# A change to a kernel

A Trainium2 kernel in raw Bass. Each change is traced through the code before it is run; then its result is given, and at the end why.

## The inputs

The reference program's inputs, by name, type and shape:

~~~text
x: float32 [16, 128, 256]
ctx_2048: float32 [16, 128, 256]
L0_attn_wq: float32 [256, 256]
L0_attn_wk: float32 [256, 256]
L0_attn_wv: float32 [256, 256]
L0_attn_wo: float32 [256, 256]
L0_attn_inv_freq: float32 [8]
L0_xattn_time_decay: float32 [256]
L0_xattn_time_first: float32 [256]
L0_ffn_w1: float32 [704, 256]
L0_ffn_w2: float32 [704, 256]
L0_ffn_w3: float32 [256, 704]
~~~

## The kernel

This version passes the check below. Parts that the changes do not touch are left out, as marked.

~~~python
from contextlib import ExitStack
import concourse.bass as bass
from concourse import mybir
ALU = mybir.AluOpType
ACT = mybir.ActivationFunctionType
AX = mybir.AxisListType
F32 = mybir.dt.float32
BF16 = mybir.dt.bfloat16
P = 128
TILES = 16
C = 256
HALVES = C // P
HEADS = 16
HD = C // HEADS
HH = HD // 2
PAD = 32
QUADS = P // PAD
BT = 4
BLK = BT * HEADS
MASK_ROWS = HD + BT
HIDDEN = 704
FH = HIDDEN // 2
FCH = 6
TP1 = P + 1
EPS = 1e-5
FLOOR = 1e-5
QMAX = 127.0
MAGIC = 12582912.0
NEG_BIG = -1e30
U_CUT = 60.0
SCALE = 1.0 / HD ** 0.5
TWO_PI_A = 6.28125
TWO_PI_B = 0.0019350051879882812
TWO_PI_C = 3.019916050561733e-07
INV_TWO_PI = 0.15915494309189535
PI_BELOW = 3.1415925
DEPTH = 4
STEPS = TILES + DEPTH
class Tile:
    def __init__(self, t):
        self.t = t
        self.pair, self.slot = divmod(t, 2)
def wait(eng, sem, count):
    if count <= 0:
        return
    eng.wait_ge(sem, count)
def run_steps(step):
    for s in range(STEPS):
        step(lambda d: Tile(s - d) if 0 <= s - d < TILES else None)
def on(tile, stage, *which):
    if tile is not None:
        stage(tile, *which)
class Due:
    def __init__(self):
        self.begun = set()
    def __call__(self, what, tile):
        if tile is None or what in self.begun:
            return False
        self.begun.add(what)
        return True
def decoder_layer(nc, x_in, xT_in, ctxT_in, wqkv_in, wo_in, w1_in, w2_in, w3_in,
                  freq_in, decay_in, first_in, ident_in, pads_in, pos_in, out):
    with ExitStack() as ctx:
        def sb(name, shape, dt=F32):
            return ctx.enter_context(nc.sbuf_tensor(name, shape, dt))
        def ps(name, shape):
            return ctx.enter_context(nc.psum_tensor(name, shape, F32))
        def sem(name):
            return ctx.enter_context(nc.semaphore(name))
        wqkv = sb("wqkv", [P, HALVES, 3 * C])
# ... lines 71 to 81 left out
        ones = sb("ones", [P, P])
        ident = sb("ident", [P, P])
        neg_eye = sb("neg_eye", [P, 2, BLK], BF16)
        pads = sb("pads", [P, 3, HD])
        pos = sb("pos", [P, 1])
        freq = sb("freq", [P, HH])
        ang = sb("ang", [P, HH])
        turns = sb("turns", [P, HH])
        sin_t = sb("sin_t", [P, HH])
        cos_t = sb("cos_t", [P, HH])
        sin_half = sb("sin_half", [P, HH])
        decay = sb("decay", [P, HALVES])
        rate = sb("rate", [P, HALVES])
        w_step = sb("w_step", [P, HALVES])
        u_past = sb("u_past", [P, HALVES])
# ... lines 97 to 103 left out
        xT = [sb(f"xT{i}", [P, HALVES, P]) for i in range(2)]
        x_res = [sb(f"x_res{i}", [P, C]) for i in range(2)]
        ctxT = [sb(f"ctxT{i}", [P, HALVES, P]) for i in range(2)]
        qk_cos = sb("qk_cos", [P, 2 * HEADS, 2, HH])
        qk_sin = sb("qk_sin", [P, 2 * HEADS, 2, HH])
        qk_rot = sb("qk_rot", [P, 2 * HEADS, PAD])
        v_pad = sb("v_pad", [P, HEADS, PAD])
        qkD = [sb(f"qkD{i}", [P, 2, PAD * HEADS]) for i in range(2)]
        vD = sb("vD", [P, PAD * HEADS])
        v_blk = [sb(f"v_blk{i}", [P, 4, QUADS, PAD]) for i in range(2)]
        quad_max = sb("quad_max", [P, 16, 2])
        row_max = sb("row_max", [P, 16])
        max_hi = sb("max_hi", [P, 16], BF16)
        max_lo = sb("max_lo", [P, 16], BF16)
        probs = sb("probs", [P, 2, 512])
        o_tok = sb("o_tok", [P, HEADS, PAD])
# ... lines 120 to 153 left out
        s_out = sb("s_out", [P, 1])
        hq32 = sb("hq32", [P, FCH * P])
        hqT = sb("hqT", [P, FCH, P], BF16)
        ps_qk = ps("ps_qk", [P, 512])
        ps_vt = ps("ps_vt", [P, 512])
        ps_v = ps_vt[:, 0:C]
        ps_s = ps("ps_s", [P, 2, 512])
        ps_o = ps("ps_o", [P, 512])
        ps_aT = ps_wo = ps_o[:, 0:C]
# ... lines 163 to 165 left out
        ps_b = ps("ps_b", [P, 512])
        ld_rope = sem("ld_rope")
        ld_wqkv = [sem(f"ld_wqkv{h}") for h in range(HALVES)]
        ld_masks = sem("ld_masks")
        ld_wo = sem("ld_wo")
        ld_wkv = sem("ld_wkv")
        ld_ffn = sem("ld_ffn")
        ld_xT = [sem(f"ld_xT{i}") for i in range(2)]
        ld_x = [sem(f"ld_x{i}") for i in range(2)]
        ld_ctx = [sem(f"ld_ctx{i}") for i in range(2)]
        stored = sem("stored")
        consts = sem("consts")
        dve_consts = sem("dve_consts")
        w3_cleared = sem("w3_cleared")
        angle = sem("angle")
        sines = sem("sines")
        rope_ready = sem("rope_ready")
# ... lines 183 to 188 left out
        w_rounded = sem("w_rounded")
        w_cut = sem("w_cut")
        ffn_ready = sem("ffn_ready")
        qk_projected = sem("qk_projected")
        v_projected = sem("v_projected")
        rope_products = sem("rope_products")
        rotated = sem("rotated")
        v_copied = sem("v_copied")
        qk_dmajor = sem("qk_dmajor")
        v_dmajor = sem("v_dmajor")
        v_blocked = sem("v_blocked")
        v_blocks = sem("v_blocks")
        scores = sem("scores")
        scored = [sem(f"scored{i}") for i in range(2)]
        weighed = sem("weighed")
# ... lines 204 to 209 left out
        heads_out = sem("heads_out")
# ... lines 211 to 257 left out
        down_done = sem("down_done")
        weight_pairs = [(w12_raw[:, :, 0, :], w12[:, :, 0, :]), (w12_raw[:, :, 1, :], w12[:, :, 1, :]),
                        (w3_raw[:], w3[:])]
        N_CONST = 9
        block = ctx.enter_context(nc.Block())
        @block.sync
        def _(sp):
            def load_xT(k):
                wait(sp, v_projected, k.t - 1)
                sp.dma_start(xT[k.slot][:], xT_in[k.t:k.t + 1].rearrange("o p h n -> (o p) h n")
                             ).then_inc(ld_xT[k.slot], 16)
            def load_ctx(k):
                wait(sp, ctx_past, k.t - 1)
                wait(sp, ctx_now, k.t - 1)
                sp.dma_start(ctxT[k.slot][:], ctxT_in[k.t:k.t + 1].rearrange("o p h n -> (o p) h n")
                             ).then_inc(ld_ctx[k.slot], 16)
            def load_x(k):
                wait(sp, res_done[0], k.t - 1)
                sp.dma_start(x_res[k.slot][:], x_in[k.t:k.t + 1].rearrange("o p c -> (o p) c")
                             ).then_inc(ld_x[k.slot], 16)
            def store(k):
                wait(sp, out_ready, k.t + 1)
                sp.dma_start(out[k.t:k.t + 1].rearrange("o p c -> (o p) c"), y_out[:]
                             ).then_inc(stored, 16)
            load_xT(Tile(0))
            for h in range(HALVES):
                sp.dma_start(wqkv[:, h, :], wqkv_in[h * P:(h + 1) * P, :]).then_inc(ld_wqkv[h], 16)
            sp.dma_start(ident[:], ident_in).then_inc(ld_masks, 16)
            sp.dma_start(wo[:], wo_in.rearrange("(h p) n -> p h n", p=P)).then_inc(ld_wo, 16)
            def load_ffn_weights():
                for i, w in enumerate((w1_in, w2_in)):
                    sp.dma_start(w12_raw[:, :, i, :], w.rearrange("(h p) n -> p h n", p=P)).then_inc(ld_ffn, 16)
                full = HIDDEN // P
                sp.wait_ge(w3_cleared, 1)
                sp.dma_start(w3_raw[:, 0:full, :],
                             w3_in[0:full * P, :].rearrange("(k p) n -> p k n", p=P)).then_inc(ld_ffn, 16)
                sp.dma_start(w3_raw[0:HIDDEN - full * P, full, :], w3_in[full * P:HIDDEN, :]).then_inc(ld_ffn, 16)
            due = Due()
            def step(at):
                if due("FFN weights", at(1)):
                    load_ffn_weights()
                on(at(-1), load_xT)
                on(at(1), load_ctx)
                on(at(1), load_x)
                on(at(4), store)
            run_steps(step)
            sp.wait_ge(stored, 16 * TILES)
        @block.tensor
        def _(pe):
            mm = nc.tensor.matmul
            def turn(dst, src, **kw):
                return mm(dst, src, ident[:], start=True, stop=True, is_transpose=True, **kw)
            def project_qk(k):
                wait(pe, ld_xT[k.slot], 16 * (k.pair + 1))
                wait(pe, rope_products, k.t)
                for h in range(HALVES):
                    if k.t == 0:
                        pe.wait_ge(ld_wqkv[h], 16)
                    last = mm(ps_qk[:], xT[k.slot][:, h, :], wqkv[:, h, 0:2 * C], start=h == 0, stop=h == 1)
                last.then_inc(qk_projected, 1)
            def project_v(k):
                wait(pe, v_blocks, k.t)
                for h in range(HALVES):
                    last = mm(ps_v, xT[k.slot][:, h, :], wqkv[:, h, 2 * C:3 * C], start=h == 0, stop=h == 1)
                last.then_inc(v_projected, 1)
            def block_v(k):
                wait(pe, v_dmajor, k.t + 1)
                for jj in range(4):
                    last = turn(ps_vt[:, jj * P:(jj + 1) * P], vD[:, jj * P:(jj + 1) * P])
                last.then_inc(v_blocked, 1)
            def score(k):
                wait(pe, qk_dmajor, k.t + 1)
                for bank in range(2):
                    wait(pe, exped[bank], k.t)
                for first_quad in (0, 2):
                    for g in range(first_quad, first_quad + 2):
                        if first_quad == 2:
                            wait(pe, scored[g - 2], k.t + 1)
                    for b in range(8):
                        for g in range(first_quad, first_quad + 2):
                            half = b % 2
                            col = (g // 2) * 256 + (b // 2) * BLK
                            rows = slice(PAD * g, PAD * g + MASK_ROWS)
                            q = qkD[k.slot][rows, 0, b * BLK:(b + 1) * BLK]
                            kk = qkD[k.slot][rows, 1, b * BLK:(b + 1) * BLK]
                            last = mm(ps_s[64 * half:64 * half + 64, g % 2, col:col + BLK], kk, q,
                                      start=(g < 2 and b < 2), stop=False, skip_group_check=True)
                            if g < 2 and b == 7:
                                last.then_inc(scored[g], 1)
                last.then_inc(scores, 1)
            def shift(k):
                wait(pe, lo_ready, k.t + 1)
                for bank in range(2):
                    for s in range(8):
# ... lines 352 to 358 left out
            def weigh_v(k, half):
                if half == 0:
                    wait(pe, res_done[0], k.t)
                    wait(pe, v_blocks, k.t + 1)
                    for bank in range(2):
                        wait(pe, exped[bank], k.t + 1)
                else:
                    wait(pe, weighed, k.t + 1)
                rows = slice(64 * half, 64 * half + 64)
                for jj in range(4):
                    for g in range(QUADS):
                        src = (g // 2) * 256 + jj * BLK
                        dst = (2 * jj + half) * BLK
                        last = mm(ps_o[PAD * g:PAD * g + PAD, dst:dst + BLK],
                                  v_blk[k.slot][rows, jj, g, :], probs[rows, g % 2, src:src + BLK],
                                  start=True, stop=True)
                last.then_inc(weighed if half == 0 else heads_out, 1)
            def turn_attn(k):
                wait(pe, attn_ready, k.t + 1)
                for h in range(HALVES):
                    last = turn(ps_aT[:, h * P:(h + 1) * P], attn[:, h * P:(h + 1) * P])
                last.then_inc(attn_turned, 1)
            def project_out(k):
                wait(pe, attnT_ready, k.t + 1)
                for h in range(HALVES):
                    last = mm(ps_wo, attnT[:, h, :], wo[:, h, :], start=h == 0, stop=h == 1)
                last.then_inc(wo_done, 1)
            def turn_k(k):
                wait(pe, x1_ready, k.t + 1)
                wait(pe, res_done[1], k.t)
                for h in range(HALVES):
                    last = turn(ps_kT[:, h * P:(h + 1) * P], x1[k.slot][:, h * P:(h + 1) * P])
                last.then_inc(k_turned, 1)
            def turn_y(k):
                wait(pe, y_ready, k.t + 1)
                for h in range(HALVES):
                    last = turn(ps_yT[:, h * P:(h + 1) * P], yT[:, h, :])
                last.then_inc(y_turned, 1)
# ... lines 397 to 420 left out
            def down(k):
                wait(pe, hqT_ready, k.t + 1)
                for c in range(FCH):
                    last = mm(ps_b[:, 0:C], hqT[:, c, :], w3[:, c, :], start=c == 0, stop=c == FCH - 1)
                last.then_inc(down_done, 1)
            def sum_weights():
                pe.wait_ge(w_sums, 3)
                mm(ps_a[:, 0:3], ones[:], wsum[:], start=True, stop=True).then_inc(w_total, 1)
            due = Due()
            def step(at):
                on(at(2), project_out)
                on(at(3), turn_y)
                on(at(0), project_qk)
                on(at(0), project_v)
                on(at(2), turn_k)
                on(at(4), turn_hq)
                on(at(1), shift)
                on(at(4), down)
                on(at(1), weigh_v, 0)
                on(at(3), turn_xq)
                on(at(1), weigh_v, 1)
                if due("ternary weights", at(3)):
                    pe.wait_ge(ffn_ready, 1)
                on(at(3), up, 0)
                if due("constants", at(0)):
                    for ready, count in ((ld_masks, 32), (consts, N_CONST), (dve_consts, 3), (ld_wo, 16)):
                        pe.wait_ge(ready, count)
                on(at(0), score)
                if due("weight sums", at(0)):
                    sum_weights()
                on(at(1), turn_attn)
                on(at(0), block_v)
                on(at(3), up, 1)
            run_steps(step)
        @block.scalar
        def _(act):
            fn = nc.scalar.activation
            act.dma_start(pos[:], pos_in).then_inc(ld_rope, 16)
            act.dma_start(freq[:], freq_in).then_inc(ld_rope, 16)
            act.dma_start(pads[:], pads_in).then_inc(ld_masks, 16)
            act.dma_start(decay[:], decay_in).then_inc(ld_wkv, 16)
            act.dma_start(u_bias[:], first_in).then_inc(ld_wkv, 16)
            act.wait_ge(angle, 7)
            fn(sin_t[:], ang[:], ACT.Sin).then_inc(sines, 1)
            fn(sin_half[:], ang[:], ACT.Sin, scale=0.5).then_inc(sines, 1)
            act.wait_ge(ld_wkv, 32)
            fn(rate[:], decay[:], ACT.Exp).then_inc(decay_exp, 1)
            act.wait_ge(decay_exp, 1)
            fn(w_step[:], rate[:], ACT.Exp, scale=-1.0).then_inc(decay_exp, 1)
            def copy_v(k):
                wait(act, v_projected, k.t + 1)
                wait(act, v_dmajor, k.t)
                fn(v_pad[:, :, 0:HD], ps_v.rearrange("p (h d) -> p h d", d=HD), ACT.Copy).then_inc(v_copied, 1)
            def copy_v_blocks(k):
                wait(act, v_blocked, k.t + 1)
                wait(act, heads_out, k.t - 1)
                fn(v_blk[k.slot][:], ps_vt[:].rearrange("p (j g d) -> p j g d", j=4, g=QUADS),
                   ACT.Copy).then_inc(v_blocks, 1)
            def exp_scores(k, bank):
                wait(act, shifted, 2 * k.t + 1 + bank)
                wait(act, heads_out, k.t)
                fn(probs[:, bank, :], ps_s[:, bank, :], ACT.Exp, scale=SCALE).then_inc(exped[bank], 1)
            def copy_attn(k):
                wait(act, attn_turned, k.t + 1)
                wait(act, wo_done, k.t)
                fn(attnT[:], ps_aT.rearrange("p (h n) -> p h n", h=HALVES),
                   ACT.Copy).then_inc(attnT_ready, 1)
            def exp_k(k):
                wait(act, k_turned, k.t + 1)
# ... lines 490 to 496 left out
            def scale_x(k):
                wait(act, s_x_ready, k.t + 1)
                wait(act, xq_turned, k.t)
                fn(xq32[:], x2[k.slot][:], ACT.Identity, bias=magic[:], scale=s_x[:]).then_inc(x_scaled, 1)
            def copy_xq(k):
                wait(act, xq_turned, k.t + 1)
                wait(act, up_done, 2 * k.t)
                fn(xqT[:], ps_a[:, 0:C].rearrange("p (h n) -> p h n", h=HALVES), ACT.Identity,
                   bias=neg_magic[:]).then_inc(xqT_ready, 1)
# ... lines 506 to 511 left out
            def copy_up(k, half):
                wait(act, up_done, 2 * k.t + 1 + half)
                wait(act, hid_done, 2 * k.t + half - 1)
                fn(up_s[half][:], ps_b[:, 0:FH], ACT.Copy).then_inc(up_copied, 1)
# ... lines 516 to 529 left out
            def round_weights():
                act.wait_ge(w_scales, 2)
                for i, (raw, dst) in enumerate(weight_pairs):
                    fn(raw, raw, ACT.Identity, bias=magic[:], scale=wrec[:, i:i + 1]).then_inc(w_rounded, 1)
            def scale_h(k):
                wait(act, s_h_ready, k.t + 1)
                wait(act, hq_turned, k.t)
                fn(hq32[:, 0:HIDDEN], hid[:], ACT.Identity, bias=magic[:], scale=s_h[:]).then_inc(h_scaled, 1)
            def copy_hq(k):
                wait(act, hq_turned, k.t + 1)
                wait(act, down_done, k.t)
                fn(hqT[:, 0:4, :], ps_a[:].rearrange("p (c n) -> p c n", n=P), ACT.Identity, bias=neg_magic[:])
                fn(hqT[:, 4:6, :], ps_b[:, C:2 * C].rearrange("p (c n) -> p c n", n=P), ACT.Identity,
                   bias=neg_magic[:]).then_inc(hqT_ready, 1)
            act.wait_ge(consts, N_CONST)
            act.wait_ge(u_cuts, 3)
            act.wait_ge(dve_consts, 3)
            due = Due()
            def step(at):
                on(at(1), copy_v_blocks)
                on(at(2), layernorm, 0)
                on(at(4), scale_h)
                on(at(3), layernorm, 1)
                on(at(2), exp_k)
                if due("rounding", at(1)):
                    round_weights()
                on(at(4), copy_hq)
                on(at(1), exp_scores, 1)
                on(at(1), exp_scores, 0)
                on(at(0), copy_v)
                on(at(3), scale_x)
                on(at(3), copy_xq)
                on(at(3), tanh_gate, 0)
                on(at(3), copy_up, 0)
                on(at(1), copy_attn)
                on(at(4), layernorm, 2)
                on(at(3), tanh_gate, 1)
                on(at(3), copy_up, 1)
            run_steps(step)
        @block.gpsimd
        def _(pool):
            g = nc.gpsimd
            g.memset(hq32[:, HIDDEN:FCH * P], MAGIC).then_inc(consts, 1)
            g.memset(past[:].rearrange("p i h n -> p (i h) n")[:, :, 0:1], 0.0).then_inc(consts, 1)
            g.memset(w_tab[:].rearrange("p i h n -> p (i h) n")[:, :, 0:1], 0.0).then_inc(consts, 1)
            g.memset(eps[:], EPS).then_inc(consts, 1)
            g.memset(minus_half[:], -0.5).then_inc(consts, 1)
            g.memset(ones[:], 1.0).then_inc(consts, 1)
            pool.wait_ge(ld_masks, 32)
            g.tensor_copy(qk_rot[:, 0:HEADS, HD:PAD], pads[:, 0:1, :].broadcast_to([P, HEADS, HD])).then_inc(consts, 1)
            g.tensor_copy(qk_rot[:, HEADS:, HD:PAD], pads[:, 1:2, :].broadcast_to([P, HEADS, HD])).then_inc(consts, 1)
            g.tensor_copy(v_pad[:, :, HD:PAD], pads[:, 2:3, :].broadcast_to([P, HEADS, HD])).then_inc(consts, 1)
            pool.wait_ge(consts, N_CONST)
            def rotate(k):
                wait(pool, rope_products, k.t + 1)
                wait(pool, qk_dmajor, k.t)
                g.tensor_tensor(qk_rot[:, :, 0:HH], qk_cos[:, :, 0, :], qk_sin[:, :, 1, :], ALU.subtract)
                g.tensor_tensor(qk_rot[:, :, HH:HD], qk_sin[:, :, 0, :], qk_cos[:, :, 1, :],
                                ALU.add).then_inc(rotated, 1)
            def weigh_past(k):
                wait(pool, k_exped, k.t + 1)
                wait(pool, ld_ctx[k.slot], 16 * (k.pair + 1))
                wait(pool, scanned, k.t)
                g.tensor_tensor(past[:, 1, :, 1:TP1], past[:, 0, :, 1:TP1], ctxT[k.slot][:],
                                ALU.mult).then_inc(ctx_past, 1)
            def weigh_now(k):
                wait(pool, k_exped, k.t + 1)
                wait(pool, ld_ctx[k.slot], 16 * (k.pair + 1))
                wait(pool, frac_done, k.t)
                g.tensor_tensor(now[:, 1], now[:, 0], ctxT[k.slot][:], ALU.mult).then_inc(ctx_now, 1)
            def add_now(k):
                wait(pool, scanned, k.t + 1)
# ... lines 602 to 643 left out
            def step(at):
                on(at(4), hidden, 0)
                on(at(3), divide)
                on(at(4), hidden, 1)
                on(at(2), inv_std, 0)
                on(at(3), inv_std, 1)
                if due("weight scales", at(3)):
                    pool.wait_ge(w_scales, 5)
                on(at(0), rotate)
                on(at(2), weigh_past)
                on(at(2), weigh_now)
                on(at(2), add_now)
                if due("ternary weights", at(2)):
                    ternary_weights()
                on(at(3), ffn_scales)
                on(at(4), inv_std, 2)
            run_steps(step)
        @block.vector
        def _(dve):
            v = nc.vector
            v.memset(magic[:], MAGIC).then_inc(dve_consts, 1)
            v.memset(neg_magic[:], -MAGIC).then_inc(dve_consts, 1)
            v.memset(w3_raw[:, FCH - 1, :], 0.0).then_inc(w3_cleared, 1)
            dve.wait_ge(ld_rope, 32)
            v.tensor_scalar(ang[:], freq[:], pos[:], None, ALU.mult).then_inc(angle, 1)
            dve.wait_ge(angle, 1)
            v.tensor_scalar(turns[:], ang[:], INV_TWO_PI, MAGIC, ALU.mult, ALU.add).then_inc(angle, 1)
            dve.wait_ge(angle, 2)
            v.tensor_scalar(turns[:], turns[:], MAGIC, None, ALU.subtract).then_inc(angle, 1)
            for i, part in enumerate((TWO_PI_A, TWO_PI_B, TWO_PI_C)):
                dve.wait_ge(angle, 3 + i)
                v.scalar_tensor_tensor(ang[:], turns[:], -part, ang[:], ALU.mult, ALU.add).then_inc(angle, 1)
            dve.wait_ge(angle, 6)
            v.tensor_scalar(ang[:], ang[:], PI_BELOW, -PI_BELOW, ALU.min, ALU.max).then_inc(angle, 1)
            dve.wait_ge(sines, 2)
            v.tensor_tensor(cos_t[:], sin_half[:], sin_half[:], ALU.mult).then_inc(rope_ready, 1)
            dve.wait_ge(rope_ready, 1)
            v.tensor_scalar(cos_t[:], cos_t[:], -2.0, 1.0, ALU.mult, ALU.add).then_inc(rope_ready, 1)
            dve.wait_ge(rope_ready, 2)
            dve.wait_ge(ld_wkv, 32)
            v.tensor_scalar(u_now[:], u_bias[:], 0.0, -U_CUT, ALU.min, ALU.max).then_inc(u_cuts, 1)
            v.tensor_scalar(u_past[:], u_bias[:], -1.0, 0.0, ALU.mult, ALU.min).then_inc(u_cuts, 1)
            dve.wait_ge(u_cuts, 2)
            v.tensor_scalar(u_past[:], u_past[:], -U_CUT, None, ALU.max).then_inc(u_cuts, 1)
            dve.wait_ge(ld_masks, 32)
            v.tensor_scalar(neg_eye[:].rearrange("p a b -> p (a b)"), ident[:], -1.0, None,
                            ALU.mult).then_inc(dve_consts, 1)
            groups = 4 * HEADS
            def rope(k):
                wait(dve, qk_projected, k.t + 1)
                wait(dve, rotated, k.t)
                src = ps_qk[:].rearrange("p (g i) -> p g i", i=HH)
                for dst, tab in ((qk_cos, cos_t), (qk_sin, sin_t)):
                    last = v.tensor_tensor(dst[:].rearrange("p a b i -> p (a b) i"), src,
                                           tab[:].unsqueeze(1).broadcast_to([P, groups, HH]), ALU.mult)
                last.then_inc(rope_products, 1)
            def to_dmajor(k):
                wait(dve, rotated, k.t + 1)
                wait(dve, scores, k.t - 1)
                v.transpose(qkD[k.slot][:].rearrange("p q (t h) -> p q h t", h=HEADS),
                            qk_rot[:].rearrange("p (q h) d -> p q h d", q=2)).then_inc(qk_dmajor, 1)
            def v_to_dmajor(k):
                wait(dve, v_copied, k.t + 1)
                wait(dve, v_blocked, k.t)
                v.transpose(vD[:].rearrange("p (t h) -> p h t", h=HEADS), v_pad[:]).then_inc(v_dmajor, 1)
            def max_quads(k):
                wait(dve, scores, k.t + 1)
                wait(dve, maxed, k.t)
                v.tensor_reduce(quad_max[:].rearrange("p s c -> p (s c)"),
                                ps_s[:].rearrange("p b (c x) -> p (b c) x", x=PAD), AX.X, ALU.max,
                                apply_transpose=True).then_inc(quad_maxed, 1)
            def max_rows(k):
                wait(dve, quad_maxed, k.t + 1)
                wait(dve, lo_ready, k.t)
                v.tensor_reduce(row_max[:], quad_max[:], AX.X, ALU.max).then_inc(maxed, 1)
            def max_hi_part(k):
                wait(dve, maxed, k.t + 1)
                wait(dve, shifted, 2 * k.t)
                v.tensor_copy(max_hi[:], row_max[:]).then_inc(hi_ready, 1)
            def max_lo_part(k):
                wait(dve, hi_ready, k.t + 1)
                v.tensor_tensor(max_lo[:], row_max[:], max_hi[:], ALU.subtract).then_inc(lo_ready, 1)
            def heads_to_tokens(k):
                wait(dve, heads_out, k.t + 1)
                wait(dve, attn_ready, k.t)
                v.transpose(o_tok[:], ps_o[:].rearrange("p (t h) -> p h t", h=HEADS)
                            ).then_inc(o_tokens, 1)
            def recip_sums(k):
                wait(dve, o_tokens, k.t + 1)
                v.reciprocal(o_rec[:], o_tok[:, :, HD]).then_inc(o_recips, 1)
            def normalise(k):
                wait(dve, o_recips, k.t + 1)
                wait(dve, attn_turned, k.t)
                v.tensor_tensor(attn[:].rearrange("p (h d) -> p h d", d=HD), o_tok[:, :, 0:HD],
                                o_rec[:].unsqueeze(2).broadcast_to([P, HEADS, HD]), ALU.mult).then_inc(attn_ready, 1)
            def residual(k, i):
                wait(dve, ln_done[i], k.t)
                if i == 0:
                    wait(dve, wo_done, k.t + 1)
                    wait(dve, ld_x[k.slot], 16 * (k.pair + 1))
                    v.tensor_tensor(res[0][:], ps_wo, x_res[k.slot][:], ALU.add).then_inc(res_done[0], 1)
                elif i == 1:
# ... lines 746 to 752 left out
            def moments(k, i):
                wait(dve, res_done[i], k.t + 1)
                v.bn_stats(stats[i][:], res[i][:]).then_inc(stats_done[i], 1)
            def mean_var(k, i):
                wait(dve, stats_done[i], k.t + 1)
                wait(dve, nmr_done[i], k.t)
                v.bn_aggr(mv[i][:], stats[i][:]).then_inc(mv_done[i], 1)
            def flat(t):
                return t[:].rearrange("p i h n -> p (i h n)")
# ... lines 762 to 766 left out
            def recip_den(k):
                wait(dve, frac_done, k.t + 1)
                wait(dve, y_ready, k.t)
                v.reciprocal(den_rec[:], frac[:, 0]).then_inc(den_recips, 1)
# ... lines 771 to 780 left out
            def recip_x(k):
                wait(dve, c_x_done, k.t + 1)
                wait(dve, x_scaled, k.t)
                v.reciprocal(s_x[:], c_x[:]).then_inc(s_x_ready, 1)
# ... lines 785 to 799 left out
            def recip_h(k):
                wait(dve, c_h_done, k.t + 1)
                wait(dve, s_h_ready, k.t)
                v.reciprocal(rec_h[:], c_h[:]).then_inc(rec_h_done, 1)
            def scale_of_h(k):
                wait(dve, rec_h_done, k.t + 1)
                wait(dve, h_scaled, k.t)
                v.tensor_scalar(s_h[:], rec_h[:], s_h0[:], QMAX, ALU.mult, ALU.mult).then_inc(s_h_ready, 1)
            def scale_of_out(k):
                wait(dve, c_h_done, k.t + 1)
                wait(dve, res_done[2], k.t)
                v.tensor_scalar(s_out[:], c_h[:], k_down[:], None, ALU.mult).then_inc(s_out_ready, 1)
# ... lines 812 to 823 left out
            def cut_weights(i):
                raw, dst = weight_pairs[i]
                dve.wait_ge(w_rounded, i + 1)
                v.tensor_scalar(raw, raw, MAGIC + 1.0, MAGIC - 1.0, ALU.min, ALU.max).then_inc(w_cut, 1)
# ... lines 828 to 836 left out
            def step(at):
                on(at(4), gate_up, 0)
                on(at(3), recip_den)
                if due("weight sums", at(1)):
                    weight_sums()
                    wkv_tables()
                on(at(1), max_quads)
                on(at(4), gate_up, 1)
                if due("weight scales", at(1)):
                    weight_scales()
                if due("last cut", at(2)):
                    cut_weights(2)
                on(at(2), residual, 0)
                on(at(1), max_rows)
                on(at(2), moments, 0)
                on(at(3), residual, 1)
                on(at(2), mean_var, 0)
                on(at(4), amax_of_h)
                on(at(3), moments, 1)
                on(at(4), floor_h)
                on(at(1), max_hi_part)
                on(at(3), mean_var, 1)
                on(at(4), recip_h)
                on(at(4), scale_of_out)
                on(at(4), scale_of_h)
                on(at(0), rope)
                on(at(1), max_lo_part)
                on(at(3), amax_of_x)
                on(at(3), floor_x)
                on(at(3), recip_x)
                if due("first cuts", at(1)):
                    cut_weights(0)
                    cut_weights(1)
                on(at(0), to_dmajor)
                on(at(2), scan)
                on(at(4), residual, 2)
                on(at(0), v_to_dmajor)
                on(at(1), heads_to_tokens)
                on(at(4), moments, 2)
                on(at(1), recip_sums)
                on(at(4), mean_var, 2)
                on(at(1), normalise)
            run_steps(step)
_OUT = (TILES, P, C)
def kernel(x, ctx_2048, L0_attn_wq, L0_attn_wk, L0_attn_wv, L0_attn_wo, L0_attn_inv_freq,
# ... lines 882 to 886 left out
    def channels_first(a):
        return np.asarray(a).reshape(TILES, P, HALVES, P).transpose(0, 3, 2, 1)
    def evens_first(w):
        return np.asarray(w).reshape(HEADS, HH, 2, C).transpose(0, 2, 1, 3).reshape(C, C)
    def by_half(p):
        return np.asarray(p).reshape(HALVES, P).T
    token = np.arange(P) % BT
    pads = np.zeros((P, 3, HD), np.float32)
    for r in range(BT):
        pads[:, 0, r] = token == r
        pads[:, 1, r] = np.where(token == r, 0.0, NEG_BIG)
    pads[:, 2, 0] = 1.0
    arrays = {
        "x_in": x,
        "xT_in": channels_first(x),
# ... lines 902 to 909 left out
        "decay_in": by_half(L0_xattn_time_decay),
        "first_in": by_half(L0_xattn_time_first),
        "ident_in": np.eye(P, dtype=np.float32),
        "pads_in": pads,
        "pos_in": np.arange(P, dtype=np.float32).reshape(P, 1),
    }
    nc = bacc.Bacc("TRN2", target_bir_lowering=False, num_devices=1)
    args = []
    for name in arrays:
        arrays[name] = np.ascontiguousarray(arrays[name])
        args.append(nc.dram_tensor(name, arrays[name].shape, mybir.dt.from_np(arrays[name].dtype),
                                   kind="ExternalInput").ap())
    args.append(nc.dram_tensor("out", _OUT, F32, kind="ExternalOutput").ap())
# ... lines 923 to 926 left out
~~~

## The check

Each version is built for the chip and then run in the instruction-level simulator with its race detector on. The run must end, and the outputs must be finite and agree with the reference within bounds. A version can fail by a data race, a semaphore race, a deadlock, NaN or inf, wrong values, a read of memory that it has not written, or a refusal by the build. The simulator fills memory that was never written with NaN and refuses most reads of bytes that still belong to an earlier tile. The race detector takes semaphore waits and drains, with what follows from them, as order. Queue order serves between TensorE's matmuls and transposes, except in the row-tile case below; on another engine it does not order a compute instruction's write after an earlier compute instruction's read, whatever the distance. It also counts as data races, when nothing orders them, two engines on one PSUM bank and 32-partition quadrant, reads included; two matmuls from different row tiles of one tiling mode into one bank and quadrant; and two Pool instructions in which different Q7 cores both read or both write the same 16 partitions, the cores being counted from each operand's start partition. A wait on an engine's compute instruction covers its earlier compute instructions. Most reads of SBUF or PSUM bytes last written under another tensor's name are refused, padding included.

## Change 1, to the kernel above

~~~diff
--- before.py
+++ after.py
@@ -59,7 +59,7 @@
         self.begun.add(what)
         return True
 def decoder_layer(nc, x_in, xT_in, ctxT_in, wqkv_in, wo_in, w1_in, w2_in, w3_in,
-                  freq_in, decay_in, first_in, ident_in, pads_in, pos_in, out):
+                  freq_in, decay_in, first_in, ident_in, mask_in, pos_in, out):
     with ExitStack() as ctx:
         def sb(name, shape, dt=F32):
             return ctx.enter_context(nc.sbuf_tensor(name, shape, dt))
@@ -82,7 +82,6 @@
         ones = sb("ones", [P, P])
         ident = sb("ident", [P, P])
         neg_eye = sb("neg_eye", [P, 2, BLK], BF16)
-        pads = sb("pads", [P, 3, HD])
         pos = sb("pos", [P, 1])
         freq = sb("freq", [P, HH])
         ang = sb("ang", [P, HH])
@@ -90,6 +89,8 @@
         sin_t = sb("sin_t", [P, HH])
         cos_t = sb("cos_t", [P, HH])
         sin_half = sb("sin_half", [P, HH])
+        sin_sq = sb("sin_sq", [P, HH])
+        turn_gain = sb("turn_gain", [P, HH])
         decay = sb("decay", [P, HALVES])
         rate = sb("rate", [P, HALVES])
         w_step = sb("w_step", [P, HALVES])
@@ -104,13 +105,11 @@
         xT = [sb(f"xT{i}", [P, HALVES, P]) for i in range(2)]
         x_res = [sb(f"x_res{i}", [P, C]) for i in range(2)]
         ctxT = [sb(f"ctxT{i}", [P, HALVES, P]) for i in range(2)]
-        qk_cos = sb("qk_cos", [P, 2 * HEADS, 2, HH])
-        qk_sin = sb("qk_sin", [P, 2 * HEADS, 2, HH])
-        qk_rot = sb("qk_rot", [P, 2 * HEADS, PAD])
-        v_pad = sb("v_pad", [P, HEADS, PAD])
+        qkv_tok = sb("qkv_tok", [P, 2, HEADS, 2 * HD])
+        v_rows = [nc.dram_tensor(f"v_rows{i}", [P, HEADS, HD], F32).ap() for i in range(2)]
+        qkT = sb("qkT", [P, PAD * HEADS])
         qkD = [sb(f"qkD{i}", [P, 2, PAD * HEADS]) for i in range(2)]
-        vD = sb("vD", [P, PAD * HEADS])
-        v_blk = [sb(f"v_blk{i}", [P, 4, QUADS, PAD]) for i in range(2)]
+        v_blk = [sb(f"v_blk{i}", [P, QUADS * 4, PAD]) for i in range(2)]
         quad_max = sb("quad_max", [P, 16, 2])
         row_max = sb("row_max", [P, 16])
         max_hi = sb("max_hi", [P, 16], BF16)
@@ -154,9 +153,8 @@
         s_out = sb("s_out", [P, 1])
         hq32 = sb("hq32", [P, FCH * P])
         hqT = sb("hqT", [P, FCH, P], BF16)
-        ps_qk = ps("ps_qk", [P, 512])
-        ps_vt = ps("ps_vt", [P, 512])
-        ps_v = ps_vt[:, 0:C]
+        ps_q = ps("ps_q", [P, 512])
+        ps_kv = ps("ps_kv", [P, 512])
         ps_s = ps("ps_s", [P, 2, 512])
         ps_o = ps("ps_o", [P, 512])
         ps_aT = ps_wo = ps_o[:, 0:C]
@@ -166,6 +164,7 @@
         ps_b = ps("ps_b", [P, 512])
         ld_rope = sem("ld_rope")
         ld_wqkv = [sem(f"ld_wqkv{h}") for h in range(HALVES)]
+        ld_ident = sem("ld_ident")
         ld_masks = sem("ld_masks")
         ld_wo = sem("ld_wo")
         ld_wkv = sem("ld_wkv")
@@ -174,6 +173,7 @@
         ld_x = [sem(f"ld_x{i}") for i in range(2)]
         ld_ctx = [sem(f"ld_ctx{i}") for i in range(2)]
         stored = sem("stored")
+        cleared = sem("cleared")
         consts = sem("consts")
         dve_consts = sem("dve_consts")
         w3_cleared = sem("w3_cleared")
@@ -189,15 +189,14 @@
         w_rounded = sem("w_rounded")
         w_cut = sem("w_cut")
         ffn_ready = sem("ffn_ready")
-        qk_projected = sem("qk_projected")
-        v_projected = sem("v_projected")
-        rope_products = sem("rope_products")
-        rotated = sem("rotated")
-        v_copied = sem("v_copied")
-        qk_dmajor = sem("qk_dmajor")
-        v_dmajor = sem("v_dmajor")
-        v_blocked = sem("v_blocked")
-        v_blocks = sem("v_blocks")
+        q_projected = sem("q_projected")
+        kv_projected = sem("kv_projected")
+        q_copied = sem("q_copied")
+        kv_copied = sem("kv_copied")
+        qk_turned = sem("qk_turned")
+        qk_moved = [sem(f"qk_moved{i}") for i in range(2)]
+        v_stored = [sem(f"v_stored{i}") for i in range(2)]
+        v_moved = [sem(f"v_moved{i}") for i in range(2)]
         scores = sem("scores")
         scored = [sem(f"scored{i}") for i in range(2)]
         weighed = sem("weighed")
@@ -258,14 +257,34 @@
         down_done = sem("down_done")
         weight_pairs = [(w12_raw[:, :, 0, :], w12[:, :, 0, :]), (w12_raw[:, :, 1, :], w12[:, :, 1, :]),
                         (w3_raw[:], w3[:])]
-        N_CONST = 9
+        N_CONST = 8
+        MOVES = 8
+        V_MOVES = 8
         block = ctx.enter_context(nc.Block())
         @block.sync
         def _(sp):
             def load_xT(k):
-                wait(sp, v_projected, k.t - 1)
+                wait(sp, q_projected, k.t - 1)
+                wait(sp, kv_projected, k.t - 1)
                 sp.dma_start(xT[k.slot][:], xT_in[k.t:k.t + 1].rearrange("o p h n -> (o p) h n")
                              ).then_inc(ld_xT[k.slot], 16)
+            def move_qk(k):
+                wait(sp, qk_turned, k.t + 1)
+                wait(sp, scores, k.t - 1)
+                for g in range(QUADS):
+                    for i in range(2):
+                        sp.dma_start(qkD[k.slot][PAD * g:PAD * g + HD, i, :],
+                                     qkT[PAD * g + HD * i:PAD * g + HD * (i + 1), :]).then_inc(qk_moved[k.slot], 16)
+            def move_v(k):
+                wait(sp, kv_copied, k.t + 1)
+                wait(sp, heads_out, k.t - 1)
+                sp.dma_start(v_rows[k.slot], qkv_tok[:, 1, :, HD:2 * HD]).then_inc(v_stored[k.slot], 16)
+                sp.wait_ge(v_stored[k.slot], 16 * (k.pair + 1))
+                src = v_rows[k.slot].rearrange("(b x l) h d -> x l h b d", x=4, l=2)
+                for x in range(4):
+                    for l in range(2):
+                        sp.dma_start(v_blk[k.slot][2 * HEADS * x + l:2 * HEADS * (x + 1):2, :, 0:HD], src[x, l]
+                                     ).then_inc(v_moved[k.slot], 16)
             def load_ctx(k):
                 wait(sp, ctx_past, k.t - 1)
                 wait(sp, ctx_now, k.t - 1)
@@ -282,7 +301,7 @@
             load_xT(Tile(0))
             for h in range(HALVES):
                 sp.dma_start(wqkv[:, h, :], wqkv_in[h * P:(h + 1) * P, :]).then_inc(ld_wqkv[h], 16)
-            sp.dma_start(ident[:], ident_in).then_inc(ld_masks, 16)
+            sp.dma_start(ident[:], ident_in).then_inc(ld_ident, 16)
             sp.dma_start(wo[:], wo_in.rearrange("(h p) n -> p h n", p=P)).then_inc(ld_wo, 16)
             def load_ffn_weights():
                 for i, w in enumerate((w1_in, w2_in)):
@@ -297,6 +316,8 @@
                 if due("FFN weights", at(1)):
                     load_ffn_weights()
                 on(at(-1), load_xT)
+                on(at(0), move_v)
+                on(at(0), move_qk)
                 on(at(1), load_ctx)
                 on(at(1), load_x)
                 on(at(4), store)
@@ -307,26 +328,22 @@
             mm = nc.tensor.matmul
             def turn(dst, src, **kw):
                 return mm(dst, src, ident[:], start=True, stop=True, is_transpose=True, **kw)
-            def project_qk(k):
+            def project_q(k):
                 wait(pe, ld_xT[k.slot], 16 * (k.pair + 1))
-                wait(pe, rope_products, k.t)
+                wait(pe, q_copied, k.t)
                 for h in range(HALVES):
                     if k.t == 0:
                         pe.wait_ge(ld_wqkv[h], 16)
-                    last = mm(ps_qk[:], xT[k.slot][:, h, :], wqkv[:, h, 0:2 * C], start=h == 0, stop=h == 1)
-                last.then_inc(qk_projected, 1)
-            def project_v(k):
-                wait(pe, v_blocks, k.t)
+                    last = mm(ps_q[:, 0:C], xT[k.slot][:, h, :], wqkv[:, h, 0:C], start=h == 0, stop=h == 1)
+                last.then_inc(q_projected, 1)
+            def project_kv(k):
+                wait(pe, ld_xT[k.slot], 16 * (k.pair + 1))
+                wait(pe, kv_copied, k.t)
                 for h in range(HALVES):
-                    last = mm(ps_v, xT[k.slot][:, h, :], wqkv[:, h, 2 * C:3 * C], start=h == 0, stop=h == 1)
-                last.then_inc(v_projected, 1)
-            def block_v(k):
-                wait(pe, v_dmajor, k.t + 1)
-                for jj in range(4):
-                    last = turn(ps_vt[:, jj * P:(jj + 1) * P], vD[:, jj * P:(jj + 1) * P])
-                last.then_inc(v_blocked, 1)
+                    last = mm(ps_kv[:], xT[k.slot][:, h, :], wqkv[:, h, C:3 * C], start=h == 0, stop=h == 1)
+                last.then_inc(kv_projected, 1)
             def score(k):
-                wait(pe, qk_dmajor, k.t + 1)
+                wait(pe, qk_moved[k.slot], 16 * MOVES * (k.pair + 1))
                 for bank in range(2):
                     wait(pe, exped[bank], k.t)
                 for first_quad in (0, 2):
@@ -359,7 +376,7 @@
             def weigh_v(k, half):
                 if half == 0:
                     wait(pe, res_done[0], k.t)
-                    wait(pe, v_blocks, k.t + 1)
+                    wait(pe, v_moved[k.slot], 16 * V_MOVES * (k.pair + 1))
                     for bank in range(2):
                         wait(pe, exped[bank], k.t + 1)
                 else:
@@ -370,7 +387,7 @@
                         src = (g // 2) * 256 + jj * BLK
                         dst = (2 * jj + half) * BLK
                         last = mm(ps_o[PAD * g:PAD * g + PAD, dst:dst + BLK],
-                                  v_blk[k.slot][rows, jj, g, :], probs[rows, g % 2, src:src + BLK],
+                                  v_blk[k.slot][rows, 4 * g + jj, :], probs[rows, g % 2, src:src + BLK],
                                   start=True, stop=True)
                 last.then_inc(weighed if half == 0 else heads_out, 1)
             def turn_attn(k):
@@ -430,8 +447,8 @@
             def step(at):
                 on(at(2), project_out)
                 on(at(3), turn_y)
-                on(at(0), project_qk)
-                on(at(0), project_v)
+                on(at(0), project_q)
+                on(at(0), project_kv)
                 on(at(2), turn_k)
                 on(at(4), turn_hq)
                 on(at(1), shift)
@@ -443,13 +460,12 @@
                     pe.wait_ge(ffn_ready, 1)
                 on(at(3), up, 0)
                 if due("constants", at(0)):
-                    for ready, count in ((ld_masks, 32), (consts, N_CONST), (dve_consts, 3), (ld_wo, 16)):
+                    for ready, count in ((ld_ident, 16), (ld_masks, 128), (consts, N_CONST), (dve_consts, 3), (ld_wo, 16)):
                         pe.wait_ge(ready, count)
                 on(at(0), score)
                 if due("weight sums", at(0)):
                     sum_weights()
                 on(at(1), turn_attn)
-                on(at(0), block_v)
                 on(at(3), up, 1)
             run_steps(step)
         @block.scalar
@@ -457,9 +473,11 @@
             fn = nc.scalar.activation
             act.dma_start(pos[:], pos_in).then_inc(ld_rope, 16)
             act.dma_start(freq[:], freq_in).then_inc(ld_rope, 16)
-            act.dma_start(pads[:], pads_in).then_inc(ld_masks, 16)
             act.dma_start(decay[:], decay_in).then_inc(ld_wkv, 16)
             act.dma_start(u_bias[:], first_in).then_inc(ld_wkv, 16)
+            for slot in range(2):
+                for g in range(QUADS):
+                    act.dma_start(qkD[slot][PAD * g + HD:PAD * g + MASK_ROWS], mask_in).then_inc(ld_masks, 16)
             act.wait_ge(angle, 7)
             fn(sin_t[:], ang[:], ACT.Sin).then_inc(sines, 1)
             fn(sin_half[:], ang[:], ACT.Sin, scale=0.5).then_inc(sines, 1)
@@ -467,15 +485,12 @@
             fn(rate[:], decay[:], ACT.Exp).then_inc(decay_exp, 1)
             act.wait_ge(decay_exp, 1)
             fn(w_step[:], rate[:], ACT.Exp, scale=-1.0).then_inc(decay_exp, 1)
-            def copy_v(k):
-                wait(act, v_projected, k.t + 1)
-                wait(act, v_dmajor, k.t)
-                fn(v_pad[:, :, 0:HD], ps_v.rearrange("p (h d) -> p h d", d=HD), ACT.Copy).then_inc(v_copied, 1)
-            def copy_v_blocks(k):
-                wait(act, v_blocked, k.t + 1)
-                wait(act, heads_out, k.t - 1)
-                fn(v_blk[k.slot][:], ps_vt[:].rearrange("p (j g d) -> p j g d", j=4, g=QUADS),
-                   ACT.Copy).then_inc(v_blocks, 1)
+            def copy_kv(k):
+                wait(act, kv_projected, k.t + 1)
+                wait(act, qk_turned, k.t)
+                wait(act, v_stored[1 - k.slot], 16 * ((k.t + 1) // 2))
+                fn(qkv_tok[:, :, :, HD:2 * HD].rearrange("p i h d -> p (i h) d"),
+                   ps_kv[:].rearrange("p (g d) -> p g d", d=HD), ACT.Copy).then_inc(kv_copied, 1)
             def exp_scores(k, bank):
                 wait(act, shifted, 2 * k.t + 1 + bank)
                 wait(act, heads_out, k.t)
@@ -546,7 +561,6 @@
             act.wait_ge(dve_consts, 3)
             due = Due()
             def step(at):
-                on(at(1), copy_v_blocks)
                 on(at(2), layernorm, 0)
                 on(at(4), scale_h)
                 on(at(3), layernorm, 1)
@@ -556,7 +570,7 @@
                 on(at(4), copy_hq)
                 on(at(1), exp_scores, 1)
                 on(at(1), exp_scores, 0)
-                on(at(0), copy_v)
+                on(at(0), copy_kv)
                 on(at(3), scale_x)
                 on(at(3), copy_xq)
                 on(at(3), tanh_gate, 0)
@@ -575,17 +589,12 @@
             g.memset(eps[:], EPS).then_inc(consts, 1)
             g.memset(minus_half[:], -0.5).then_inc(consts, 1)
             g.memset(ones[:], 1.0).then_inc(consts, 1)
-            pool.wait_ge(ld_masks, 32)
-            g.tensor_copy(qk_rot[:, 0:HEADS, HD:PAD], pads[:, 0:1, :].broadcast_to([P, HEADS, HD])).then_inc(consts, 1)
-            g.tensor_copy(qk_rot[:, HEADS:, HD:PAD], pads[:, 1:2, :].broadcast_to([P, HEADS, HD])).then_inc(consts, 1)
-            g.tensor_copy(v_pad[:, :, HD:PAD], pads[:, 2:3, :].broadcast_to([P, HEADS, HD])).then_inc(consts, 1)
+            for i in range(2):
+                g.memset(v_blk[i][:, :, HD:PAD], 0.0).then_inc(cleared, 1)
+            pool.wait_ge(cleared, 2)
+            for i in range(2):
+                g.memset(v_blk[i][:, :, HD:HD + 1], 1.0).then_inc(consts, 1)
             pool.wait_ge(consts, N_CONST)
-            def rotate(k):
-                wait(pool, rope_products, k.t + 1)
-                wait(pool, qk_dmajor, k.t)
-                g.tensor_tensor(qk_rot[:, :, 0:HH], qk_cos[:, :, 0, :], qk_sin[:, :, 1, :], ALU.subtract)
-                g.tensor_tensor(qk_rot[:, :, HH:HD], qk_sin[:, :, 0, :], qk_cos[:, :, 1, :],
-                                ALU.add).then_inc(rotated, 1)
             def weigh_past(k):
                 wait(pool, k_exped, k.t + 1)
                 wait(pool, ld_ctx[k.slot], 16 * (k.pair + 1))
@@ -649,7 +658,6 @@
                 on(at(3), inv_std, 1)
                 if due("weight scales", at(3)):
                     pool.wait_ge(w_scales, 5)
-                on(at(0), rotate)
                 on(at(2), weigh_past)
                 on(at(2), weigh_now)
                 on(at(2), add_now)
@@ -679,33 +687,33 @@
             v.tensor_tensor(cos_t[:], sin_half[:], sin_half[:], ALU.mult).then_inc(rope_ready, 1)
             dve.wait_ge(rope_ready, 1)
             v.tensor_scalar(cos_t[:], cos_t[:], -2.0, 1.0, ALU.mult, ALU.add).then_inc(rope_ready, 1)
-            dve.wait_ge(rope_ready, 2)
+            v.tensor_tensor(sin_sq[:], sin_t[:], sin_t[:], ALU.mult).then_inc(rope_ready, 1)
+            dve.wait_ge(rope_ready, 3)
+            v.tensor_tensor(turn_gain[:], cos_t[:], cos_t[:], ALU.mult).then_inc(rope_ready, 1)
+            dve.wait_ge(rope_ready, 4)
+            v.tensor_tensor(turn_gain[:], turn_gain[:], sin_sq[:], ALU.add).then_inc(rope_ready, 1)
+            dve.wait_ge(rope_ready, 5)
             dve.wait_ge(ld_wkv, 32)
             v.tensor_scalar(u_now[:], u_bias[:], 0.0, -U_CUT, ALU.min, ALU.max).then_inc(u_cuts, 1)
             v.tensor_scalar(u_past[:], u_bias[:], -1.0, 0.0, ALU.mult, ALU.min).then_inc(u_cuts, 1)
             dve.wait_ge(u_cuts, 2)
             v.tensor_scalar(u_past[:], u_past[:], -U_CUT, None, ALU.max).then_inc(u_cuts, 1)
-            dve.wait_ge(ld_masks, 32)
+            dve.wait_ge(ld_ident, 16)
             v.tensor_scalar(neg_eye[:].rearrange("p a b -> p (a b)"), ident[:], -1.0, None,
                             ALU.mult).then_inc(dve_consts, 1)
-            groups = 4 * HEADS
-            def rope(k):
-                wait(dve, qk_projected, k.t + 1)
-                wait(dve, rotated, k.t)
-                src = ps_qk[:].rearrange("p (g i) -> p g i", i=HH)
-                for dst, tab in ((qk_cos, cos_t), (qk_sin, sin_t)):
-                    last = v.tensor_tensor(dst[:].rearrange("p a b i -> p (a b) i"), src,
-                                           tab[:].unsqueeze(1).broadcast_to([P, groups, HH]), ALU.mult)
-                last.then_inc(rope_products, 1)
-            def to_dmajor(k):
-                wait(dve, rotated, k.t + 1)
-                wait(dve, scores, k.t - 1)
-                v.transpose(qkD[k.slot][:].rearrange("p q (t h) -> p q h t", h=HEADS),
-                            qk_rot[:].rearrange("p (q h) d -> p q h d", q=2)).then_inc(qk_dmajor, 1)
-            def v_to_dmajor(k):
-                wait(dve, v_copied, k.t + 1)
-                wait(dve, v_blocked, k.t)
-                v.transpose(vD[:].rearrange("p (t h) -> p h t", h=HEADS), v_pad[:]).then_inc(v_dmajor, 1)
+            def copy_q(k):
+                wait(dve, q_projected, k.t + 1)
+                wait(dve, qk_turned, k.t)
+                v.tensor_tensor(qkv_tok[:, 0, :, 0:HD].rearrange("p h (a i) -> p h a i", i=HH),
+                                ps_q[:, 0:C].rearrange("p (h a i) -> p h a i", a=2, i=HH),
+                                turn_gain[:].unsqueeze(1).unsqueeze(1).broadcast_to([P, HEADS, 2, HH]),
+                                ALU.mult).then_inc(q_copied, 1)
+            def turn_qk(k):
+                wait(dve, q_copied, k.t + 1)
+                wait(dve, kv_copied, k.t + 1)
+                wait(dve, qk_moved[1 - k.slot], 16 * MOVES * ((k.t + 1) // 2))
+                v.transpose(qkT[:].rearrange("p (y h l) -> p h y l", h=HEADS, l=2), qkv_tok[:, 0]
+                            ).then_inc(qk_turned, 1)
             def max_quads(k):
                 wait(dve, scores, k.t + 1)
                 wait(dve, maxed, k.t)
@@ -726,7 +734,7 @@
             def heads_to_tokens(k):
                 wait(dve, heads_out, k.t + 1)
                 wait(dve, attn_ready, k.t)
-                v.transpose(o_tok[:], ps_o[:].rearrange("p (t h) -> p h t", h=HEADS)
+                v.transpose(o_tok[:], ps_o[:].rearrange("p (y h l) -> p h y l", h=HEADS, l=2)
                             ).then_inc(o_tokens, 1)
             def recip_sums(k):
                 wait(dve, o_tokens, k.t + 1)
@@ -859,7 +867,7 @@
                 on(at(4), recip_h)
                 on(at(4), scale_of_out)
                 on(at(4), scale_of_h)
-                on(at(0), rope)
+                on(at(0), copy_q)
                 on(at(1), max_lo_part)
                 on(at(3), amax_of_x)
                 on(at(3), floor_x)
@@ -867,10 +875,9 @@
                 if due("first cuts", at(1)):
                     cut_weights(0)
                     cut_weights(1)
-                on(at(0), to_dmajor)
+                on(at(0), turn_qk)
                 on(at(2), scan)
                 on(at(4), residual, 2)
-                on(at(0), v_to_dmajor)
                 on(at(1), heads_to_tokens)
                 on(at(4), moments, 2)
                 on(at(1), recip_sums)
@@ -890,12 +897,12 @@
         return np.asarray(w).reshape(HEADS, HH, 2, C).transpose(0, 2, 1, 3).reshape(C, C)
     def by_half(p):
         return np.asarray(p).reshape(HALVES, P).T
-    token = np.arange(P) % BT
-    pads = np.zeros((P, 3, HD), np.float32)
+    col = np.arange(PAD * HEADS)
+    token = 2 * (col // (2 * HEADS)) + col % 2
+    mask = np.zeros((BT, 2, PAD * HEADS), np.float32)
     for r in range(BT):
-        pads[:, 0, r] = token == r
-        pads[:, 1, r] = np.where(token == r, 0.0, NEG_BIG)
-    pads[:, 2, 0] = 1.0
+        mask[r, 0] = token % BT == r
+        mask[r, 1] = np.where(token % BT == r, 0.0, NEG_BIG)
     arrays = {
         "x_in": x,
         "xT_in": channels_first(x),
@@ -910,7 +917,7 @@
         "decay_in": by_half(L0_xattn_time_decay),
         "first_in": by_half(L0_xattn_time_first),
         "ident_in": np.eye(P, dtype=np.float32),
-        "pads_in": pads,
+        "mask_in": mask,
         "pos_in": np.arange(P, dtype=np.float32).reshape(P, 1),
     }
     nc = bacc.Bacc("TRN2", target_bir_lowering=False, num_devices=1)
~~~

### Trace

1. Hunks in order.
- The `pads_in` argument becomes `mask_in`, and the `pads` buffer goes.
- `sin_sq` and `turn_gain` are added.
- `qk_cos`, `qk_sin`, `qk_rot`, `v_pad` and `vD` are replaced by `qkv_tok`, DRAM `v_rows`, and `qkT`. `v_blk` becomes [P,16,32].
- `ps_qk`/`ps_vt` become `ps_q`/`ps_kv`.
- Nine semaphores go and thirteen come. `N_CONST` becomes 8.
- SP gains `move_qk` and `move_v`. PE gets `project_q`/`project_kv` and loses `block_v`.
- Act gets mask DMAs and `copy_kv`. Pool clears `v_blk` and loses `rotate`.
- DVE gets the gain, `copy_q` and `turn_qk`. `heads_to_tokens` reads (y h l). The host builds `mask`.

2. Algebra. Does dropping the rotation change the scores? The mask admits only keys whose token equals the query's, so q and k share one position and one angle per pair. The rotated dot product is the plain one times cos²+sin². `turn_gain` is that factor, indexed by i and broadcast over h and a, and it is applied to q only. The values hold.

3. Gain chain. `rope_ready` counts 1 (square), 2 (cos_t), 3 (sin_sq). The wait at 3 precedes cos², which gives 4. The wait at 4 precedes the in-place add, which gives 5, and the wait at 5 precedes use. `sin_t` is covered by `sines` 2. Closed.

4. Layout of q and k. `ps_kv` columns 0..255 are k and 256..511 are v. `(i h)` has strides 512 and 32, so it merges, and i=0 receives k at columns 16..31. `turn_qk` puts quadrant g, token t=2y+l, head h, dim d at `qkT[32g+d, 32y+2h+l]`. Rows 0..15 are q and 16..31 are k. `move_qk` takes `PAD*g+HD*i`, 16 rows, into `qkD[32g:32g+16, i]`: 8 DMAs, equal to `MOVES`.

5. Mask. Block b covers columns 64b..64b+63, so y is 2b and 2b+1, tokens 4b..4b+3. The host has `token = 2 * (col // 32) + col % 2`, which is the same order. Rows 32g+16..32g+19 are filled in both slots by 8 DMAs, giving `ld_masks` 128, awaited before `score(0)`. The `MASK_ROWS` = 20 rows are all written under the name `qkD`.

6. Maxima. Does the new order break `max_rows`, which folds two 32-column groups? Key partitions 0..31 of a block are tokens 4b and 4b+1, and query columns 0..31 are the same two. The other group is fully masked, as in the old order. The position within the 64 stays identical for keys and queries. Closed. `shift` is partly left out, but its index space is unchanged.

7. V placement. `weigh_v` reads partition 64half+32yy+2h+l, index 4g+jj, which should be token 32g+8jj+4half+2yy+l. In `(b x l)`, b=4g+jj and x=2half+yy. The DMA writes partitions `32x+l : 32(x+1) : 2`, one per h, thus 32x+2h+l. These agree. Eight DMAs over (x,l) cover 128 partitions. The partition step of 2 lies in dim 0; the one-row rule on step is stated for compute engines, and the DMA rule asks for partitions in dim 0. Columns 16..31 are set to 0 by Pool, then column 16 to 1.0 after `cleared` 2. Consts are 6+2=8. PE waits `consts` before the first weighing.

8. Output. `ps_o` column 64b+32yy+2h+l is 32y+2h+l, and `heads_to_tokens` uses the same (y h l). The sum row is d=16, as `recip_sums` reads.

9. Operands. `copy_q` has four-dim views of equal shape [P,16,2,8], with one PSUM input. Does `transpose` accept [P,16,16,2] against [P,16,32]? Both stream 512 elements and 32 per block, and the partition count is equal. The Trainium skill gives 32x32 blocks but does not say that the two views must have one shape. The passing transposes all had equal shapes, so a builder refusal stays a residual risk.

10. `qkv_tok` reuse. `copy_kv(k)` waits `qk_turned` k (k half read) and `v_stored[1-slot]` at 16*((k+1)//2): k=0 gives 0, k=1 gives 16, k=2 gives 16 on slot 1 (tile 1), k=15 gives 128 on slot 0 (tile 14, its eighth). `copy_q` waits `qk_turned` k. `turn_qk` waits both copies, and `qk_moved[1-slot]` 128*((k+1)//2) before overwriting `qkT`. Closed.

11. Destinations. `move_qk(2)` waits `scores` 1, so tile 0's reads are over. `move_v(2)` waits `heads_out` 1. That follows PE's wait for `v_moved[0]` 128, so both the `v_blk[0]` readers and the DMAs reading `v_rows[0]` are done. The DRAM read after write is ordered by `sp.wait_ge(v_stored[k.slot], 16*(pair+1))`, the full count that the Trainium skill's DMA page requires.

12. Semaphore mixing. `qk_moved[0]` next rises for tile 2, after `qk_turned` 3 and `scores` 1. `score(0)` has by then met 128, and `turn_qk(1)` precedes it on DVE. `v_moved[0]` rises again only after tile 0's heads. `v_stored[0]` for tile 2 needs `kv_copied` 3, after `copy_kv(1)` has met 16. No wait can be met by a neighbour's increments.

13. PSUM and xT. `project_q` waits `q_copied` k and `project_kv` waits `kv_copied` k, in separate banks. `load_xT(k)` waits both projections at k-1. Closed.

14. Deadlock. Step 0: Act's preamble needs `ld_ident` through `dve_consts`, issued before the loop. `copy_kv(0)`, `move_v(0)`, `turn_qk(0)`, `move_qk(0)`, `score(0)` follow. PE then blocks in `sum_weights`. DVE finishes step 0, SP reaches step 1 and issues FFN loads first, `weight_sums` runs, PE resumes. Step 1: `round_weights` precedes `copy_kv(1)` and needs `w_scales`, placed in DVE before `turn_qk(1)`. Middle step s: `copy_kv(s)` follows `exp_scores(s-1)`, which needs `max_lo_part(s-1)`, ahead of `turn_qk(s)`. SP's `load_x(s-1)` now sits behind `move_qk(s)`, but its consumer `residual(s-1,0)` is in step s+1. `ctx` likewise. In steps 16..19 the moves vanish. No cycle on printed lines.

15. Removed waits. Pool's `rotate` waited on DVE and DVE waited on `rotated`; PE waited `v_blocks`, Act `v_blocked`. Printed users keep their own: `weigh_past` has `scanned`, `weigh_now` has `frac_done`, `mean_var` has `nmr_done`, `weigh_v` has `res_done[0]`, `copy_hq` has `down_done`. `scan`, `divide`, `hidden`, `ffn_scales` and others are left out and cannot be checked for borrowed order.

16. Weighing. The printed lines yield no fault. The riskiest access is the DRAM round trip in `move_v`, closed by the `v_stored` wait and, for reuse, `heads_out` k-1. Residual risks are the unequal transpose views and any hidden stage that leaned on a removed wait. The forecast is a pass.

Verdict before the run: it passes the check (chance of passing: 77 in 100).

### Result

The version passed the check.

## Why change 1 passed

A near version deadlocked:

~~~text
DeadlockException: Deadlock detected!
simulate(): machine quiescent with 6 timeline(s) still parked — deadlock:
  Core 0: PE is stuck at I-574 (EventSemaphore, just before kernel.py:360): consts (Sem116) is 8 and must be >= 9. Everything found on this core that adds to it has run; PL I-4547 (Memset, kernel.py:596) is the last in program order.
  Core 0: PL is stuck at I-4549 (EventSemaphore, just before kernel.py:624): consts (Sem116) is 8 and must be >= 9. Everything found on this core that adds to it has run; PL I-4547 (Memset, kernel.py:596) is the last in program order.
[cut]
~~~

From that version to this one:

~~~diff
--- before.py
+++ after.py
@@ -258,5 +258,5 @@
         weight_pairs = [(w12_raw[:, :, 0, :], w12[:, :, 0, :]), (w12_raw[:, :, 1, :], w12[:, :, 1, :]),
                         (w3_raw[:], w3[:])]
-        N_CONST = 9
+        N_CONST = 8
         MOVES = 8
         V_MOVES = 8
~~~

Change 1 removes three Pool `tensor_copy` increments of `consts` and adds two, so the constant most easily left stale is `N_CONST`. Pool now raises `consts` six times by the memsets of `hq32`, `past`, `w_tab`, `eps`, `minus_half` and `ones`, and twice by `g.memset(v_blk[i][:, :, HD:HD + 1], 1.0).then_inc(consts, 1)`. The two zero fills raise `cleared` instead. The total is 8, and `N_CONST = 8` matches it.

The near version kept `N_CONST = 9`. Its message says `consts` "is 8 and must be >= 9", that everything found that adds to it has run, and that a Pool Memset is the last such instruction. That is the count above. Pool parks at `pool.wait_ge(consts, N_CONST)` before its loop, and PE parks in its "constants" waits before `score`. Act has the same wait before its own loop, so it is likely among the six parked timelines, though the printed part does not name it.

The deciding rule is in the code and the message: a wait for at least a count never ends when all increments sum to less. The other risk, the `v_rows` round trip through DRAM, is held by `sp.wait_ge(v_stored[k.slot], 16 * (k.pair + 1))`. Removing that wait was not run.

On a chip. No chip run of this version is shown, and a pass in the simulator leaves that open.

The trace in hindsight. The forecast was right. Step 7 decided the near version's point: "Consts are 6+2=8" recounts correctly and equals `N_CONST`. Recounts agree: 8 moves of 16 give 128 per tile, mask loads give 128, `v_stored` for k=15 gives 128, and `rope_ready` ends at 5. Step 14 followed the waits but did not return to `consts`; step 7 had closed it. The pass settles step 9's doubt that the builder might refuse views of unequal shape in `transpose`, and step 15's doubt about hidden stages, as far as this check reaches. Steps 6 and 15 rested partly on left-out lines (`shift`, `scan`, `divide`, `hidden`, `ffn_scales`), and step 9 on unknown builder behaviour.

To carry over. When a change replaces set-up instructions that raise a shared counting semaphore, recount every remaining `then_inc` on it, leaving out those moved to another semaphore, and compare the sum with the constant that each engine waits for.
